# A change to a kernel

A Trainium2 kernel in raw Bass. Each change is traced through the code before it is run; then its result is given, and at the end why.

## The inputs

From the reference program:

~~~python
kernel_name = 'mk_sandwich_d1_jaxref_r8_7fdab2'
_drawn_inputs = setup_inputs
def setup_inputs(seed: int=0):
    np.random.seed(seed)
    _w = jnp.asarray
    def _L0_attn_setup():
        import jax, jax.numpy as jnp
        import numpy as np
        B, T, C, R = (8, 128, 128, 64)
        EPS = 1e-05
        key = jax.random.key(seed)
        ks = jax.random.split(key, 8)
        x = jax.random.normal(ks[0], (B, T, C), dtype=jnp.float32)
        W_attn = jax.random.normal(ks[1], (3 * C, C), dtype=jnp.float32) * 0.02
        W_proj = jax.random.normal(ks[2], (C, C), dtype=jnp.float32) * 0.02
        lora_attn_A = jax.random.normal(ks[3], (C, R), dtype=jnp.float32) * 0.02
        lora_attn_B = jax.random.normal(ks[4], (R, 3 * C), dtype=jnp.float32) * 0.02
        lora_proj_A = jax.random.normal(ks[5], (C, R), dtype=jnp.float32) * 0.02
        lora_proj_B = jax.random.normal(ks[6], (R, C), dtype=jnp.float32) * 0.02
        bn_gamma = jnp.ones((3 * C,), dtype=jnp.float32)
        bn_beta = jnp.zeros((3 * C,), dtype=jnp.float32)
        return {'x': x, 'W_attn': W_attn, 'W_proj': W_proj, 'lora_attn_A': lora_attn_A, 'lora_attn_B': lora_attn_B, 'lora_proj_A': lora_proj_A, 'lora_proj_B': lora_proj_B, 'bn_gamma': bn_gamma, 'bn_beta': bn_beta}
    _L0_attn_in = _L0_attn_setup()
    def _L0_ffn_setup():
        import jax, jax.numpy as jnp
        import numpy as np
        E = 16
        F_C = 2.0
        D = 128
        I = 4 * D
        IS = 2 * D
        B, S = (4, 128)
        key = jax.random.key(seed)
        ks = jax.random.split(key, 8)
        w = 0.02
        return {'hidden_states': jax.random.normal(ks[0], (B, S, D), dtype=jnp.float32), 'gate_w': jax.random.normal(ks[1], (E, D), dtype=jnp.float32) * w, 'Wg': jax.random.normal(ks[2], (E, I, D), dtype=jnp.float32) * w, 'Wu': jax.random.normal(ks[3], (E, I, D), dtype=jnp.float32) * w, 'Wd': jax.random.normal(ks[4], (E, D, I), dtype=jnp.float32) * w, 'Sg': jax.random.normal(ks[5], (IS, D), dtype=jnp.float32) * w, 'Su': jax.random.normal(ks[6], (IS, D), dtype=jnp.float32) * w, 'Sd': jax.random.normal(ks[7], (D, IS), dtype=jnp.float32) * w}
    _L0_ffn_in = _L0_ffn_setup()
    _d = {'L0_attn_x': _L0_attn_in['x'], 'L0_attn_W_attn': _L0_attn_in['W_attn'], 'L0_attn_W_proj': _L0_attn_in['W_proj'], 'L0_attn_lora_attn_A': _L0_attn_in['lora_attn_A'], 'L0_attn_lora_attn_B': _L0_attn_in['lora_attn_B'], 'L0_attn_lora_proj_A': _L0_attn_in['lora_proj_A'], 'L0_attn_lora_proj_B': _L0_attn_in['lora_proj_B'], 'L0_attn_bn_gamma': _L0_attn_in['bn_gamma'], 'L0_attn_bn_beta': _L0_attn_in['bn_beta'], 'L0_ffn_gate_w': _L0_ffn_in['gate_w'], 'L0_ffn_Wg': _L0_ffn_in['Wg'], 'L0_ffn_Wu': _L0_ffn_in['Wu'], 'L0_ffn_Wd': _L0_ffn_in['Wd'], 'L0_ffn_Sg': _L0_ffn_in['Sg'], 'L0_ffn_Su': _L0_ffn_in['Su'], 'L0_ffn_Sd': _L0_ffn_in['Sd']}
    _x0 = _d['L0_attn_x']
    _d['L0_attn_x'] = jax.random.normal(jax.random.fold_in(jax.random.key(seed), 1), (16, 256, 128), dtype=_x0.dtype)
    del _x0
    return _d
def setup_inputs(seed=0):
    import zlib
    import numpy as np
    out = dict(_drawn_inputs(seed))
    spreads = {'L0_attn_bn_gamma': (1.0, 0.2), 'L0_attn_bn_beta': (0.0, 0.1)}
    factors = {}
    for name, (base, spread) in spreads.items():
        noise = np.random.default_rng([zlib.crc32(name.encode()), seed]).standard_normal(out[name].shape)
        drawn = base * np.exp(spread * noise) if base else spread * noise
        out[name] = jnp.asarray(drawn.astype(out[name].dtype))
    for name, factor in factors.items():
        out[name] = (out[name] * factor).astype(out[name].dtype)
    return out
~~~

## The kernel

This version passes the check below. Parts that the changes do not touch are left out, as marked.

~~~python
from contextlib import ExitStack
import concourse.bass as bass
from concourse import mybir
F32 = mybir.dt.float32
BF16 = mybir.dt.bfloat16
F16 = mybir.dt.float16
I32 = mybir.dt.int32
ALU = mybir.AluOpType
ACT = mybir.ActivationFunctionType
AX = mybir.AxisListType.X
P = 128
EPS = 1e-5
MASKED = -1.0e30
ds = bass.ds
def pipeline(eng, body, steps, lo, hi, turn=2):
    for n in range(lo):
        body(n // turn, n % turn)
    with eng.Fori(lo // turn, hi // turn) as h:
        for k in range(turn):
            body(h, k)
    for n in range(hi, steps):
        body(n // turn, n % turn)
def stage(h, k, behind, count, turn=2):
    n = turn * h + k - behind
    if isinstance(n, int) and not 0 <= n < count:
        return None
    return n, h + (k - behind) // turn, (k - behind) % turn
def need(eng, semaphore, value):
    if not isinstance(value, int) or value > 0:
        eng.wait_ge(semaphore, value)
def build(nc, x, low_rank_in, attn_w_in, ffn_w_in, w_experts, out):
    TOK = x.shape[0]
    D = x.shape[1]
    NT = TOK // P
    B = TOK // 256
    R = low_rank_in.shape[0]
    E = w_experts.shape[0]
    CAP = TOK * 2 // E
    NS = CAP // P
    IC = w_experts.shape[2] // (3 * P)
    GU = 2 * IC * P
    SC = (ffn_w_in.shape[1] - E) // (3 * P)
    NG = TOK // 512
    NCH = TOK // P
    ROW = D + E
    DIGITS = 15
    FOUR_BIT = 21
    LEFT = (2 * DIGITS - 2 - FOUR_BIT) // 2 + 1
    UPPER = DIGITS - 8
    SIGNED = 3
    UP64 = 2.0 ** 64
    SCALE = float(D) ** -0.5
    W_UP = 64.0
    assert D == P and CAP == 512 and E * 8 == P and NCH * E == 512 and NG * 2 == DIGITS + 1
    table = nc.dram_tensor("token_table", [TOK, ROW], F32, kind="Internal").ap()
    acc = nc.dram_tensor("ffn_sum", [TOK, D], F32, kind="Internal").ap()
    with ExitStack() as ctx:
        def sb(name, shape, dt=F32):
            return ctx.enter_context(nc.sbuf_tensor(name, shape, dt))
        def sem(name):
            return ctx.enter_context(nc.semaphore(name))
        bank = [ctx.enter_context(nc.psum_tensor(f"bank{i}", [P, 512], F32)) for i in range(8)]
        x_sb = sb("x_sb", [P, NT, D])
        xT = sb("xT", [P, TOK])
        ident = sb("ident", [P, P])
# ... lines 66 to 68 left out
        before = sb("before", [P, P], F16)
# ... lines 70 to 103 left out
        mix = sb("mix", [P, D])
        mix_bias = sb("mix_bias", [P, 1])
        p2T_raw = sb("p2T_raw", [P, D])
        p2T_mean = sb("p2T_mean", [P, 1])
        outw = sb("outw", [P, 2, D])
# ... lines 109 to 116 left out
        vals = sb("vals", [P, 2, 256])
        zT = sb("zT", [P, 2, 256])
        top = sb("top", [P, 2, 2])
        nbias = sb("nbias", [P, 2, 2])
        probs = sb("probs", [P, 2, 384])
        psums = sb("psums", [P, 2, 2])
        rsums = sb("rsums", [P, 2, 2])
        probsT = sb("probsT", [P, 2, 384])
        f = sb("f", [P, 2, 2, D])
        squares = sb("squares", [P, D])
        square_sum = sb("square_sum", [P, 2, 2])
        stat2 = sb("stat2", [P, 2, 2, 6])
        mv2 = sb("mv2", [P, 2, 2, 2])
        veps2 = sb("veps2", [P, 2, 4])
        rstd2 = sb("rstd2", [P, 2, 4])
        xr = sb("xr", [P, 2, 2, D])
        xrT = sb("xrT", [P, 2, 256])
# ... lines 134 to 191 left out
        pool_waited = sem("pool_waited")
# ... lines 193 to 206 left out
        fold_dve = sem("fold_dve")
# ... lines 208 to 210 left out
        z_copied = sem("z_copied")
        scores_done = sem("scores_done")
        max_step = sem("max_step")
        exp_done = sem("exp_done")
        rsums_done = sem("rsums_done")
        probs_turned = sem("probs_turned")
        probsT_ready = sem("probsT_ready")
        xT_now_loaded = [sem(f"xT_now_loaded{i}") for i in range(2)]
        vals_done = sem("vals_done")
        vals_copied = sem("vals_copied")
        f_done = sem("f_done")
        f_ready = sem("f_ready")
        f_squared = sem("f_squared")
        x2_ready = sem("x2_ready")
        x2_stats = sem("x2_stats")
        norm_aggr = sem("norm_aggr")
        norm_var = sem("norm_var")
        f_var = sem("f_var")
        norm_pow = sem("norm_pow")
        xr_less_mean = sem("xr_less_mean")
        xr_ready = sem("xr_ready")
        xr_stored = [sem(f"xr_stored{i}") for i in range(2)]
        xr_turned = sem("xr_turned")
        xrT_ready = sem("xrT_ready")
# ... lines 235 to 286 left out
        fin_ready_pool = sem("fin_ready_pool")
        fin_ready_dve = sem("fin_ready_dve")
        stored = sem("stored")
        PER_MAX, PER_IDX = 3, 4
        FIRST, PER = 12, 3
        SOFT = ((0, 3 * NT // 4), (3 * NT // 4, NT))
        SOFT_STEP = B + 3
        A_STEPS, A_LO, A_HI = B + 7, 8, B - 2
        E_TURN, E_LO, E_HI = 4, 4, E - 4
# ... lines 296 to 300 left out
        def normed(g, i, width):
            return xn[:, ds(g, 1), i, 0:width].rearrange("p a d -> p (a d)")
# ... lines 303 to 313 left out
            def load_now(n, k):
                need(sp, vals_done, n - 1)
                sp.dma_start(xT_now[:, k, :], xT[:, ds(256 * n, 256)]).then_inc(xT_now_loaded[k], 16)
            def body(h, k):
                if s := stage(h, k, -1, B):
                    load_now(s[0], s[2])
                if s := stage(h, k, 4, B):
                    n, _, kk = s
                    sp.wait_ge(xr_ready, n + 1)
                    sp.dma_start(table_v[:, ds(2 * n, 2), 0:D], xr[:, kk, :, :]).then_inc(xr_stored[kk], 16)
                if s := stage(h, k, 5, B):
                    n, _, kk = s
                    sp.wait_ge(xrT_ready, n + 1)
                    sp.dma_start(xT[:, ds(256 * n, 256)], xrT[:, kk, :]).then_inc(xrT_kept[kk], 16)
# ... lines 328 to 341 left out
            def load_gate_up(e, k):
                sp.wait_ge(gu_hi_ready, e - 1)
                sp.wait_ge(gu_lo_ready, e - 1)
                sp.dma_start(w_gu[:, k, :], w_experts[ds(e, 1), :, 0:GU].rearrange("a p n -> p (a n)")
                             ).then_inc(gu_loaded[k], 16)
            def load_down(e, k):
                sp.wait_ge(eo_done, e - 1)
                sp.dma_start(w_down[:, k, :], w_experts[ds(e, 1), :, GU:].rearrange("a p n -> p (a n)")
                             ).then_inc(down_loaded[k], 16)
# ... lines 351 to 370 left out
        def _(pool):
            done = [0]
            def step(ins):
                done[0] += 1
                ins.then_inc(consts_step, 1)
                pool.wait_ge(consts_step, done[0])
            def diagonal(tile, value, base, fill_where=ALU.not_equal):
                return nc.gpsimd.affine_select(out=tile, in_=tile, compare_op=fill_where, fill=value, base=base,
                                               pattern=[[-1, tile.shape[-1]]], channel_multiplier=1)
# ... lines 380 to 383 left out
            step(nc.gpsimd.memset(causal[:], 0.0))
            for lo in (0, 256):
                step(nc.gpsimd.affine_select(out=causal[:, lo:lo + P], in_=causal[:, lo:lo + P], compare_op=ALU.is_ge,
                                             fill=MASKED, base=0, pattern=[[-1, P]], channel_multiplier=1))
            step(nc.gpsimd.memset(ones16[:], 1.0))
            nc.gpsimd.memset(ones[:], 1.0).then_inc(consts_ready, 1)
            def first(h, k):
                if s := stage(h, k, 0, NG):
                    g = s[0]
                    pool.wait_ge(ln1_var, g + 1)
                    need(pool, ln1_done_act, 2 * (g - 1))
                    nc.gpsimd.tensor_tensor(rstd[:, k, :], veps[:, k, :], neg_half[:, :],
                                            ALU.pow).then_inc(ln1_rstd, 1)
# ... lines 397 to 425 left out
            step(nc.gpsimd.memset(scan_keep[:, :, 0:1], 0.0))
            nc.gpsimd.memset(rank_steps[:, :, 32:33], 1.0).then_inc(consts_ready, 1)
            def body(h, k):
                if s := stage(h, k, 4, B):
                    n, hh, kk = s
                    pool.wait_ge(norm_var, n + 2)
                    need(pool, xr_turned, n - 1)
                    need(pool, xr_stored[kk], 16 * hh)
                    nc.gpsimd.tensor_tensor(xr[:, kk, :, :], x_sb[:, ds(2 * n, 2), :],
                                            mv2[:, 1 - kk, :, 0:1].to_broadcast([P, 2, D]),
                                            ALU.subtract).then_inc(xr_less_mean, 1)
                    pool.wait_ge(xr_less_mean, n + 1)
                    pool.wait_ge(norm_pow, n + 2)
                    nc.gpsimd.tensor_tensor(xr[:, kk, :, :], xr[:, kk, :, :],
                                            rstd2[:, 1 - kk, 2:4].unsqueeze(2).to_broadcast([P, 2, D]),
                                            ALU.mult).then_inc(xr_ready, 1)
                if s := stage(h, k, 2, B + 2):
                    n, _, kk = s
                    if not isinstance(n, int) or n < B:
                        pool.wait_ge(f_squared, 2 * n + 2)
                    need(pool, norm_pow, n - 1)
                    pool.sem_inc(pool_waited, 1)
                    nc.gpsimd.tensor_scalar(veps2[:, kk, 0:2], square_sum[:, kk, :], 1.0 / D, EPS, ALU.mult,
                                            ALU.add).then_inc(f_var, 1)
                    pool.wait_ge(f_var, n + 1)
                    pool.wait_ge(norm_var, n + 1)
                    need(pool, xr_ready, n - 2)
                    nc.gpsimd.tensor_tensor(rstd2[:, kk, :], veps2[:, kk, :], neg_half[:, :],
                                            ALU.pow).then_inc(norm_pow, 1)
            pipeline(pool, body, A_STEPS, A_LO, A_HI)
            with pool.Fori(0, NG // 2) as h:
                for k in range(2):
                    g = 2 * h + k
                    for c in range(SC):
                        pool.wait_ge(sh_gelu, SC * g + c + 1)
                        pool.wait_ge(sh_up, SC * g + c + 1)
                        nc.gpsimd.tensor_tensor(shid[:, k, c, :], sgelu[:, c, :], sup[:, c, :],
                                                ALU.mult).then_inc(sh_hid, 1)
            def gather(s):
                n, _, k4 = s
                k = k4 % 2
                pool.wait_ge(score_stored, 16)
                pool.wait_ge(idx_step, PER_IDX * (n + 1))
                need(pool, xg_turned, n - 1)
                need(pool, kept, n - 1)
                pool.sem_inc(pool_waited, 1)
                for t in range(NS):
                    nc.gpsimd.indirect_dma_start(
                        out=xg[:, k, t, :], out_offset=None, in_=table[:, :],
                        in_offset=bass.IndirectOffsetOnAxis(ap=idx_in[:, k4, t:t + 1], axis=0)).then_inc(gathered[k], 16)
# ... lines 476 to 494 left out
            def experts(h, k):
                if s := stage(h, k, -2, E, E_TURN):
                    gather(s)
                if s := stage(h, k, 1, E, E_TURN):
                    scatter(s)
# ... lines 500 to 519 left out
        def _(pe):
# ... lines 521 to 578 left out
            pe.wait_ge(fold_dve, 12)
            nc.tensor.matmul(bank[4][:, 0:1], wns[:, 1, :], bn[:, 7, 0:1], start=True, stop=True).then_inc(fold_pe, 1)
            pe.wait_ge(xT_ready, NG)
            pe.wait_ge(ffn_loaded, 16)
            def body(h, k):
                s0, s1, s2 = stage(h, k, 0, B), stage(h, k, 1, B), stage(h, k, 2, B)
                if s0:
                    n, _, kk = s0
                    sp_bank = bank[1 + kk]
                    need(pe, exp_done, 2 * (n - 1))
                    nc.tensor.matmul(sp_bank[:, 0:384], ident16[:, :], causal[:, :], start=True, stop=False)
                    pe.wait_ge(z_copied, n + 1)
                    nc.tensor.matmul(sp_bank[:, 0:P], zT[:, kk, 0:P], xT[:, ds(256 * n, P)], start=False, stop=False)
                    nc.tensor.matmul(sp_bank[:, P:384], zT[:, kk, P:256], xT[:, ds(256 * n, 256)],
                                     start=False, stop=True).then_inc(scores_done, 1)
                if s2:
                    n, _, kk = s2
                    pe.wait_ge(probsT_ready, n + 1)
                    pe.wait_ge(vals_copied, n + 1)
                    need(pe, f_ready, 2 * n)
                    nc.tensor.matmul(bank[5][:, 0:P], probsT[:, kk, 0:P], vals[:, kk, 0:P], start=True, stop=True)
                    nc.tensor.matmul(bank[5][:, P:256], probsT[:, kk, P:256], vals[:, kk, 0:P],
                                     start=True, stop=False)
                    nc.tensor.matmul(bank[5][:, P:256], probsT[:, kk, 256:384], vals[:, kk, P:256],
                                     start=False, stop=True).then_inc(f_done, 1)
                if s1:
                    n, _, kk = s1
                    pe.wait_ge(exp_done, 2 * n + 2)
                    need(pe, probsT_ready, n)
                    for j in range(3):
                        last = nc.tensor.transpose(bank[3][:, j * P:(j + 1) * P], probs[:, kk, j * P:(j + 1) * P],
                                                   ident[:, :])
                    last.then_inc(probs_turned, 1)
                if s := stage(h, k, -1, B):
                    turn_queries(s[0])
                if s := stage(h, k, 5, B):
                    n, _, kk = s
                    pe.wait_ge(xr_ready, n + 1)
                    need(pe, xrT_ready, n)
                    for j in range(2):
                        last = nc.tensor.transpose(bank[6][:, j * P:(j + 1) * P], xr[:, kk, j, :], ident[:, :])
                    last.then_inc(xr_turned, 1)
                if s0:
                    n, hh, kk = s0
                    if isinstance(n, int) and n == 0:
                        pe.wait_ge(fold_dve, 17)
                    pe.wait_ge(xT_now_loaded[kk], 16 * (hh + 1))
                    need(pe, vals_copied, n)
                    for j in range(2):
                        last = nc.tensor.matmul(bank[4][:, j * P:(j + 1) * P], xT_now[:, kk, j * P:(j + 1) * P],
                                                outw[:, 0, :], start=True, stop=True)
                    last.then_inc(vals_done, 1)
                if s := stage(h, k, 6, B):
                    n, _, kk = s
                    pe.wait_ge(xrT_ready, n + 1)
                    if isinstance(n, int) and 2 * n >= SOFT[1][0]:
                        pe.wait_ge(z_copied, B)
                        logits, m = bank[0], n - SOFT[1][0] // 2
                    else:
                        logits, m = bank[7], n
                    for j in range(2):
                        last = nc.tensor.matmul(logits[:, ds(2 * E * m + E * j, E)], xrT[:, kk, j * P:(j + 1) * P],
                                                gate[:, :], start=True, stop=True)
                    last.then_inc(logits_done, 1)
            def turn_queries(n):
                need(pe, z_copied, n)
                nc.tensor.matmul(bank[0][:, 0:256], mix[:, :], xT[:, ds(256 * n, 256)],
                                 start=True, stop=True).then_inc(z_done, 1)
            pe.wait_ge(fold_dve, 14)
            turn_queries(0)
            nc.tensor.matmul(bank[6][:, 0:D], bv_wide[:, :], p2T[:, :], start=True, stop=True).then_inc(fold_pe, 1)
            pipeline(pe, body, A_STEPS, A_LO, A_HI)
            for p in range(2):
# ... lines 652 to 659 left out
            def out_half(g, a):
                if a == 0:
                    pe.wait_ge(sh_hid, SC * (g + 1))
                    need(pe, sh_out_copied, g)
                for j in range(2 * a, 2 * a + 2):
                    for c in range(SC):
                        last = nc.tensor.matmul(bank[5][:, j * D:(j + 1) * D],
                                                shid[:, g % 2, c, j * P:(j + 1) * P], sd[:, c, :],
                                                start=c == 0, stop=c == SC - 1)
                if a == 1:
                    last.then_inc(sh_out_done, 1)
            def sum_counts(i):
                pe.wait_ge(counted, i + 1)
                if i >= SIGNED:
                    pe.wait_ge(counted_act, i - SIGNED + 1)
                nc.tensor.matmul(bank[6][:, 0:7], same_expert[:, :], count[:, :],
                                 start=True, stop=True).then_inc(counts_summed, 1)
# ... lines 677 to 711 left out
            def look_up(s):
                n, _, k = s
                pe.wait_ge(started_ready, n + 1)
                need(pe, idx_step, PER_IDX * n)
                for t in range(NS):
                    last = nc.tensor.matmul(bank[0][:, t * 33:t * 33 + 33], started[:, k % 2, t * P:(t + 1) * P],
                                            rank_steps[:, ds(n, 1), :].rearrange("p a j -> p (a j)"),
                                            start=True, stop=True)
                last.then_inc(looked_up, 1)
            def turn_tokens(s):
                n, h, k = s
                pe.wait_ge(gathered[k % 2], 16 * NS * (2 * h + k // 2 + 1))
                need(pe, xgT_lo_ready, n)
                for t in range(NS):
                    last = nc.tensor.transpose(bank[1][:, t * P:(t + 1) * P], xg[:, k % 2, t, 0:D], ident[:, :])
                last.then_inc(xg_turned, 1)
            def product(dst, k, c):
                cols = slice(c * P, (c + 1) * P)
                nc.tensor.matmul(dst, w_gu_hi[:, k, cols], xgT_hi[:, k, :], start=True, stop=False)
                nc.tensor.matmul(dst, w_gu_hi[:, k, cols], xgT_lo[:, k, :], start=False, stop=False)
                return nc.tensor.matmul(dst, w_gu_lo[:, k, cols], xgT_hi[:, k, :], start=False, stop=True)
            def gate_up(s, c):
                n, _, k = s
                if c == 0:
                    pe.wait_ge(gu_lo_ready, n + 1)
                    pe.wait_ge(gu_hi_ready, n + 1)
                    pe.wait_ge(xgT_hi_ready, n + 1)
                    pe.wait_ge(xgT_lo_ready, n + 1)
                need(pe, gelu_done, IC * n + c - 1)
                product(bank[2 + c % 2][:, :], k % 2, c).then_inc(gate_done, 1)
                need(pe, hid_done, IC * n + c - 1)
                product(bank[4 + c % 2][:, :], k % 2, IC + c).then_inc(up_done, 1)
# ... lines 744 to 781 left out
        def _(act):
# ... lines 783 to 801 left out
            def first_norm(h, k):
# ... lines 803 to 811 left out
                if s := stage(h, k, 1, NG):
                    g, _, kk = s
                    act.wait_ge(ln1_turned, g + 1)
                    nc.scalar.activation(xT[:, ds(512 * g, 512)], bank[kk][:, :], ACT.Copy).then_inc(xT_ready, 1)
                    if isinstance(g, int) and g < 2:
                        prepare(g + 1)
            pipeline(act, first_norm, NG + 1, 4, NG)
            def body(h, k):
                s0 = stage(h, k, 0, B)
                if s := stage(h, k, 1, B):
                    n, _, kk = s
                    act.wait_ge(probs_turned, n + 1)
                    need(act, f_done, n - 1)
                    nc.scalar.activation(probsT[:, kk, :], bank[3][:, 0:384], ACT.Copy).then_inc(probsT_ready, 1)
                if s := stage(h, k, -1, B):
                    copy_queries(s[0], s[2])
                if s0:
                    n, _, kk = s0
                    act.wait_ge(max_step, PER_MAX * (n + 1))
                    need(act, probs_turned, n - 1)
                    need(act, rsums_done, n - 1)
                    for j, (lo, hi) in enumerate(((0, P), (P, 384))):
                        nc.scalar.activation(probs[:, kk, lo:hi], bank[1 + kk][:, lo:hi], ACT.Exp,
                                             bias=nbias[:, kk, j:j + 1], scale=SCALE,
                                             accum_out=psums[:, kk, j:j + 1]).then_inc(exp_done, 1)
                    act.wait_ge(vals_done, n + 1)
                    need(act, f_done, n - 1)
                    nc.scalar.activation(vals[:, kk, :], bank[4][:, 0:256], ACT.Copy).then_inc(vals_copied, 1)
                if s := stage(h, k, 5, B):
                    n, hh, kk = s
                    act.wait_ge(xr_turned, n + 1)
                    need(act, logits_done, n - 1)
                    need(act, xrT_kept[kk], 16 * hh)
                    nc.scalar.activation(xrT[:, kk, :], bank[6][:, 0:256], ACT.Copy).then_inc(xrT_ready, 1)
                if s := stage(h, k, 2, B):
                    n, _, kk = s
                    act.wait_ge(f_ready, 2 * (n + 1))
                    need(act, f_var, n - 1)
                    for j in range(2):
                        need(act, f_squared, 2 * n + j)
                        nc.scalar.activation(squares[:, :], f[:, kk, j, :], ACT.Square,
                                             accum_out=square_sum[:, kk, j:j + 1]).then_inc(f_squared, 1)
                if isinstance(h, int) and 2 * h + k == SOFT_STEP:
                    soft_exponents(0)
            def soft_exponents(p):
                act.wait_ge(soft_dve[p], 2)
                lo, hi = SOFT[p]
                nc.scalar.activation(logit[:, lo:hi, :], logit[:, lo:hi, :], ACT.Exp).then_inc(soft_exp[p], 1)
            def copy_queries(n, k):
                act.wait_ge(z_done, n + 1)
                need(act, scores_done, n - 1)
                nc.scalar.activation(zT[:, k, :], bank[0][:, 0:256], ACT.Identity,
                                     bias=mix_bias[:, 0:1]).then_inc(z_copied, 1)
            act.wait_ge(fold_dve, 15)
            copy_queries(0, 0)
            pipeline(act, body, A_STEPS, A_LO, A_HI)
            soft_exponents(1)
            act.wait_ge(score_turned, 1)
            nc.scalar.activation(by_expert[:, :], bank[0][:, :], ACT.Copy).then_inc(by_expert_ready, 1)
            def count_signs(i):
                k = i % 2
                act.wait_ge(search_step, FIRST + PER * i)
                nc.scalar.activation(below[:, :], cand[:, k, 3:4].bitcast(F32), ACT.Copy, scale=UP64).then_inc(below_ready, 1)
                act.wait_ge(below_ready, i - SIGNED + 1)
                nc.scalar.activation(signs[:, :], by_expert[:, :], ACT.Sign, bias=below[:, 0:1],
                                     scale=UP64 * (1.0 - 2.0 ** -24), accum_out=count[:, 2:3]).then_inc(counted_act, 1)
# ... lines 878 to 894 left out
            def weights_hi(s):
                n, h, k4 = s
                k = k4 % 2
                act.wait_ge(gu_loaded[k], 16 * (2 * h + k4 // 2 + 1))
                need(act, up_done, IC * (n - 1))
                nc.scalar.activation(w_gu_hi[:, k, :], w_gu[:, k, :], ACT.Copy, scale=W_UP).then_inc(gu_hi_ready, 1)
            def tokens_hi(s):
                n, _, k = s
                act.wait_ge(xg_turned, n + 1)
                need(act, up_done, IC * (n - 1))
                nc.scalar.activation(xgT_hi[:, k % 2, :], bank[1][:, :], ACT.Copy).then_inc(xgT_hi_ready, 1)
            def experts(h, k):
                this, following = stage(h, k, 0, E, E_TURN), stage(h, k, -1, E, E_TURN)
                def gelus(c):
                    n = this[0]
                    act.wait_ge(gate_done, IC * n + c + 1)
                    need(act, hid_done, IC * n + c - 1)
                    nc.scalar.activation(gelu[:, c % 2, :], bank[2 + c % 2][:, :], ACT.Gelu,
                                         scale=1.0 / W_UP).then_inc(gelu_done, 1)
# ... lines 914 to 928 left out
            def last_norm(h, k):
                g, _, kk = stage(h, k, 0, NG)
                act.wait_ge(fin_shift, g + 1)
                for i in range(4):
                    v = acc_sb[:, ds(4 * g + i, 1), :].rearrange("p a d -> p (a d)")
                    nc.scalar.activation(v, v, ACT.Identity, bias=shiftm[:, kk, i:i + 1],
                                         scale=rstd[:, kk, i:i + 1]).then_inc(fin_normed, 1)
            pipeline(act, last_norm, NG, 2, NG)
        @block.vector
        def _(dve):
# ... lines 939 to 958 left out
            def shift_and_norm(g, k, i):
                if i == 0:
                    dve.wait_ge(ln1_rstd, g + 1)
                    need(dve, ln1_done_act, 2 * (g - 1))
                    nc.vector.scalar_tensor_tensor(out=shiftm[:, k, :], in0=mv[:, k, :, 0], scalar=-1.0,
                                                   in1=rstd[:, k, :], op0=ALU.mult, op1=ALU.mult).then_inc(ln1_shift, 1)
                nc.vector.tensor_scalar(normed(g, i, D), x_sb[:, ds(4 * g + i, 1), :].rearrange("p a d -> p (a d)"),
                                        mv[:, k, i, 0:1], rstd[:, k, i:i + 1], ALU.subtract,
                                        ALU.mult).then_inc(ln1_done, 1)
# ... lines 968 to 986 left out
            dve.wait_ge(fold_dve, 3)
            nc.vector.tensor_tensor(bn[:, 1, :], bn[:, 0, :], bn[:, 0, :], ALU.mult).then_inc(fold_dve, 1)
            dve.wait_ge(fold_pe, 3)
            dve.wait_ge(fold_dve, 4)
            nc.vector.tensor_tensor(bn[:, 2, :], bank[5][:, 0:3], bn[:, 1, :], ALU.subtract).then_inc(fold_dve, 1)
            dve.wait_ge(fold_dve, 5)
            nc.vector.tensor_scalar(bn[:, 3, :], bn[:, 2, :], 0.0, EPS, ALU.max, ALU.add).then_inc(fold_dve, 1)
            dve.wait_ge(fold_pow, 1)
            nc.vector.tensor_tensor(bn[:, 5, :], bn[:, 4, :], gamma[:, :], ALU.mult).then_inc(fold_dve, 1)
            dve.wait_ge(fold_dve, 7)
            for j in range(2):
                nc.vector.tensor_scalar(wns[:, j, :], wn[:, j, :], bn[:, 5, j:j + 1], None, ALU.mult).then_inc(fold_dve, 1)
            nc.vector.tensor_tensor(bn[:, 6, :], bn[:, 0, :], bn[:, 5, :], ALU.mult).then_inc(fold_dve, 1)
            nc.vector.tensor_scalar(wns[:, 2, :], wn[:, 2, :], bn[:, 5, 2:3], None, ALU.mult).then_inc(fold_dve, 1)
            dve.wait_ge(fold_dve, 10)
            nc.vector.tensor_tensor(bn[:, 7, :], beta[:, :], bn[:, 6, :], ALU.subtract).then_inc(fold_dve, 1)
            dve.wait_ge(fold_dve, 12)
            nc.vector.tensor_copy(bv_wide[:, :], bn[:, 7, 2:3].to_broadcast([P, P])).then_inc(fold_dve, 1)
            dve.wait_ge(fold_pe, 4)
            nc.vector.tensor_copy(mix[:, :], bank[3][:, 0:D]).then_inc(fold_dve, 1)
            dve.wait_ge(fold_pe, 6)
            nc.vector.tensor_copy(mix_bias[:, :], bank[4][:, 0:1]).then_inc(fold_dve, 1)
            nc.vector.tensor_copy(outw[:, 0, :], bank[5][:, 0:D]).then_inc(fold_dve, 1)
            dve.wait_ge(fold_pe, 7)
            nc.vector.tensor_copy(outw[:, 1, :], bank[6][:, 0:D]).then_inc(fold_dve, 1)
            dve.wait_ge(fold_dve, 17)
            def body(h, k):
                if s := stage(h, k, 1, B):
                    n, _, kk = s
                    dve.wait_ge(exp_done, 2 * n + 2)
                    need(dve, f_ready, 2 * (n - 1))
                    nc.vector.reciprocal(rsums[:, kk, :], psums[:, kk, :]).then_inc(rsums_done, 1)
                if s := stage(h, k, 0, B):
                    n, _, kk = s
                    dve.wait_ge(scores_done, n + 1)
                    for j, (lo, hi) in enumerate(((0, P), (P, 384))):
                        nc.vector.tensor_reduce(top[:, kk, j:j + 1], bank[1 + kk][:, lo:hi], AX,
                                                ALU.max).then_inc(max_step, 1)
                    dve.wait_ge(max_step, PER_MAX * n + 2)
                    nc.vector.tensor_scalar(nbias[:, kk, :], top[:, kk, :], -SCALE, None, ALU.mult).then_inc(max_step, 1)
                if s := stage(h, k, 2, B):
                    n, _, kk = s
                    dve.wait_ge(f_done, n + 1)
                    dve.wait_ge(rsums_done, n + 1)
                    for j in range(2):
                        nc.vector.scalar_tensor_tensor(
                            out=f[:, kk, j, :], in0=bank[5][:, j * D:(j + 1) * D], scalar=rsums[:, kk, j:j + 1],
                            in1=outw[:, 1, :], op0=ALU.mult, op1=ALU.add).then_inc(f_ready, 1)
                if s := stage(h, k, 3, B):
                    n, _, kk = s
                    dve.wait_ge(norm_pow, n + 1)
                    for j in range(2):
                        xt = x_sb[:, ds(2 * n + j, 1), :].rearrange("p a d -> p (a d)")
                        nc.vector.scalar_tensor_tensor(out=xt, in0=f[:, kk, j, :], scalar=rstd2[:, kk, j:j + 1],
                                                       in1=xt, op0=ALU.mult, op1=ALU.add).then_inc(x2_ready, 1)
                    for j in range(2):
                        dve.wait_ge(x2_ready, 2 * n + 1 + j)
                        dve.sem_inc(dve_waited, 1)
                        nc.vector.bn_stats(stat2[:, 1 - kk, j, :],
                                           x_sb[:, ds(2 * n + j, 1), :].rearrange("p a d -> p (a d)")).then_inc(x2_stats, 1)
                if s := stage(h, k, 2, B + 2):
                    n, _, kk = s
                    if not isinstance(n, int) or 0 < n <= B:
                        dve.wait_ge(x2_stats, 2 * n)
                    need(dve, xr_less_mean, n - 2)
                    dve.sem_inc(dve_waited, 1)
                    for j in range(2):
                        nc.vector.bn_aggr(mv2[:, kk, j, :], stat2[:, kk, j, :]).then_inc(norm_aggr, 1)
                    dve.wait_ge(norm_aggr, 2 * n + 2)
                    need(dve, norm_pow, n - 1)
                    nc.vector.tensor_scalar(veps2[:, kk, 2:4], mv2[:, kk, :, 1], EPS, None, ALU.add).then_inc(norm_var, 1)
                if isinstance(h, int) and 2 * h + k == SOFT_STEP:
                    soft_less_max(0)
                if isinstance(h, int) and 2 * h + k == SOFT_STEP + 1:
                    soft_divide(0)
            def soft_less_max(p):
                lo, hi = SOFT[p]
                dve.wait_ge(logits_done, hi // 2)
                lg = bank[(7, 0)[p]][:, 0:(hi - lo) * E].rearrange("p (t e) -> p t e", e=E)
                nc.vector.tensor_reduce(rmax[:, lo:hi], lg, AX, ALU.max).then_inc(soft_dve[p], 1)
                dve.wait_ge(soft_dve[p], 1)
                nc.vector.tensor_tensor(logit[:, lo:hi, :], lg, rmax[:, lo:hi].unsqueeze(2).to_broadcast([P, hi - lo, E]),
                                        ALU.subtract).then_inc(soft_dve[p], 1)
            def soft_divide(p):
                lo, hi = SOFT[p]
                dve.wait_ge(soft_exp[p], 1)
                nc.vector.tensor_reduce(rsum[:, lo:hi], logit[:, lo:hi, :], AX, ALU.add).then_inc(soft_dve[p], 1)
                dve.wait_ge(soft_dve[p], 3)
                nc.vector.reciprocal(rinv[:, lo:hi], rsum[:, lo:hi]).then_inc(soft_dve[p], 1)
                dve.wait_ge(soft_dve[p], 4)
                nc.vector.tensor_tensor(score[:, lo:hi, :], logit[:, lo:hi, :],
                                        rinv[:, lo:hi].unsqueeze(2).to_broadcast([P, hi - lo, E]),
                                        ALU.mult).then_inc(soft_dve[p], 1)
            pipeline(dve, body, A_STEPS, A_LO, A_HI)
            soft_less_max(1)
            soft_divide(1)
            dve.wait_ge(consts_ready, 2)
            nc.vector.tensor_scalar(digit_clamped[:, :, :], digit_shift[:, :, :], 0.0, None, ALU.max).then_inc(search_step, 1)
            dve.wait_ge(search_step, 1)
            nc.vector.tensor_tensor(digit_bits[:, :, :], digits[:, :, :], digit_clamped[:, :, :],
# ... lines 1087 to 1147 left out
                def flat(a):
                    return a[:, :, :].rearrange("p e j -> p (e j)")
# ... lines 1150 to 1170 left out
            def start_slots(s):
                n, _, k = s
                need(dve, looked_up, n - 1)
                nc.vector.tensor_scalar(started[:, k % 2, :], slot_row[:, :], first_rank[:, ds(n, 1)], None,
                                        ALU.is_ge).then_inc(started_ready, 1)
# ... lines 1176 to 1187 left out
            def keep_scores(s):
                n, h, k4 = s
                dve.wait_ge(gathered[k4 % 2], 16 * NS * (2 * h + k4 // 2 + 1))
                need(dve, eo_scaled, 2 * (n - 3))
                nc.vector.tensor_scalar(weight[:, k4, :].unsqueeze(2), xg[:, k4 % 2, :, ds(D + n, 1)], 1.0 / W_UP, None,
                                        ALU.mult).then_inc(kept, 1)
            def weights_lo(s):
                n, _, k4 = s
                k = k4 % 2
                dve.wait_ge(gu_hi_ready, n + 1)
                need(dve, up_done, IC * (n - 1))
                nc.vector.scalar_tensor_tensor(out=w_gu_lo[:, k, :], in0=w_gu[:, k, :], scalar=W_UP,
                                               in1=w_gu_hi[:, k, :], op0=ALU.mult,
                                               op1=ALU.subtract).then_inc(gu_lo_ready, 1)
            def tokens_lo(s):
                n, _, k4 = s
                k = k4 % 2
                dve.wait_ge(xgT_hi_ready, n + 1)
                need(dve, up_done, IC * (n - 1))
                nc.vector.tensor_tensor(xgT_lo[:, k, :], bank[1][:, :], xgT_hi[:, k, :],
                                        ALU.subtract).then_inc(xgT_lo_ready, 1)
# ... lines 1209 to 1230 left out
                def hidden(c):
                    if this:
                        n, _, kk = this
                        if c == 0:
                            need(dve, eo_done, n - 1)
                        dve.wait_ge(gelu_done, IC * n + c + 1)
                        dve.wait_ge(up_done, IC * n + c + 1)
                        nc.vector.tensor_tensor(hid[:, kk % 2, c, :], gelu[:, c % 2, :], bank[4 + c % 2][:, :],
                                                ALU.mult).then_inc(hid_done, 1)
# ... lines 1240 to 1281 left out
            def last_shift(g, k):
                dve.wait_ge(fin_pow, g + 1)
                need(dve, fin_normed, 4 * (g - 1))
                nc.vector.scalar_tensor_tensor(out=shiftm[:, k, :], in0=mv[:, k, :, 0], scalar=-1.0, in1=rstd[:, k, :],
                                               op0=ALU.mult, op1=ALU.mult).then_inc(fin_shift, 1)
            def last_add(g):
                dve.wait_ge(fin_normed, 4 * g + 4)
                t = ds(4 * g + 2, 2)
                nc.vector.tensor_tensor(x_sb[:, t, :], x_sb[:, t, :], acc_sb[:, t, :], ALU.add).then_inc(fin_ready_dve, 1)
# ... lines 1291 to 1298 left out
def kernel(**inputs):
# ... lines 1300 to 1319 left out
    args = {k: nc.dram_tensor(f"in_{k}", v.shape, mybir.dt.from_np(v.dtype), kind="ExternalInput").ap()
            for k, v in arrays.items()}
    out = nc.dram_tensor("out", (x.shape[0] * x.shape[1], d), F32, kind="ExternalOutput").ap()
# ... lines 1323 to 1326 left out
~~~

## The check

Each version is built for the chip and then run in the instruction-level simulator with its race detector on. The run must end, and the outputs must be finite and agree with the reference within bounds. A version can fail by a data race, a semaphore race, a deadlock, NaN or inf, wrong values, a read of memory that it has not written, or a refusal by the build. The simulator fills memory that was never written with NaN and refuses most reads of bytes that still belong to an earlier tile.

## Change 1, to the kernel above

~~~diff
--- before.py
+++ after.py
@@ -117,12 +117,10 @@
         vals = sb("vals", [P, 2, 256])
         zT = sb("zT", [P, 2, 256])
         top = sb("top", [P, 2, 2])
-        nbias = sb("nbias", [P, 2, 2])
         probs = sb("probs", [P, 2, 384])
         psums = sb("psums", [P, 2, 2])
-        rsums = sb("rsums", [P, 2, 2])
+        eps_psum2 = sb("eps_psum2", [P, 2, 2])
         probsT = sb("probsT", [P, 2, 384])
-        f = sb("f", [P, 2, 2, D])
         squares = sb("squares", [P, D])
         square_sum = sb("square_sum", [P, 2, 2])
         stat2 = sb("stat2", [P, 2, 2, 6])
@@ -212,14 +210,13 @@
         scores_done = sem("scores_done")
         max_step = sem("max_step")
         exp_done = sem("exp_done")
-        rsums_done = sem("rsums_done")
+        psums_squared = sem("psums_squared")
         probs_turned = sem("probs_turned")
         probsT_ready = sem("probsT_ready")
         xT_now_loaded = [sem(f"xT_now_loaded{i}") for i in range(2)]
         vals_done = sem("vals_done")
         vals_copied = sem("vals_copied")
         f_done = sem("f_done")
-        f_ready = sem("f_ready")
         f_squared = sem("f_squared")
         x2_ready = sem("x2_ready")
         x2_stats = sem("x2_stats")
@@ -287,7 +284,7 @@
         fin_ready_pool = sem("fin_ready_pool")
         fin_ready_dve = sem("fin_ready_dve")
         stored = sem("stored")
-        PER_MAX, PER_IDX = 3, 4
+        PER_MAX, PER_IDX = 2, 4
         FIRST, PER = 12, 3
         SOFT = ((0, 3 * NT // 4), (3 * NT // 4, NT))
         SOFT_STEP = B + 3
@@ -384,7 +381,7 @@
             step(nc.gpsimd.memset(causal[:], 0.0))
             for lo in (0, 256):
                 step(nc.gpsimd.affine_select(out=causal[:, lo:lo + P], in_=causal[:, lo:lo + P], compare_op=ALU.is_ge,
-                                             fill=MASKED, base=0, pattern=[[-1, P]], channel_multiplier=1))
+                                             fill=-MASKED, base=0, pattern=[[-1, P]], channel_multiplier=1))
             step(nc.gpsimd.memset(ones16[:], 1.0))
             nc.gpsimd.memset(ones[:], 1.0).then_inc(consts_ready, 1)
             def first(h, k):
@@ -426,6 +423,13 @@
             step(nc.gpsimd.memset(scan_keep[:, :, 0:1], 0.0))
             nc.gpsimd.memset(rank_steps[:, :, 32:33], 1.0).then_inc(consts_ready, 1)
             def body(h, k):
+                if s := stage(h, k, 1, B):
+                    n, _, kk = s
+                    pool.wait_ge(exp_done, 2 * n + 2)
+                    need(pool, f_var, n - 1)
+                    nc.gpsimd.scalar_tensor_tensor(out=eps_psum2[:, kk, :], in0=psums[:, kk, :], scalar=EPS,
+                                                   in1=psums[:, kk, :], op0=ALU.mult,
+                                                   op1=ALU.mult).then_inc(psums_squared, 1)
                 if s := stage(h, k, 4, B):
                     n, hh, kk = s
                     pool.wait_ge(norm_var, n + 2)
@@ -443,11 +447,13 @@
                     n, _, kk = s
                     if not isinstance(n, int) or n < B:
                         pool.wait_ge(f_squared, 2 * n + 2)
-                    need(pool, norm_pow, n - 1)
-                    pool.sem_inc(pool_waited, 1)
-                    nc.gpsimd.tensor_scalar(veps2[:, kk, 0:2], square_sum[:, kk, :], 1.0 / D, EPS, ALU.mult,
-                                            ALU.add).then_inc(f_var, 1)
-                    pool.wait_ge(f_var, n + 1)
+                        pool.wait_ge(psums_squared, n + 1)
+                        need(pool, norm_pow, n - 1)
+                        pool.sem_inc(pool_waited, 1)
+                        nc.gpsimd.scalar_tensor_tensor(out=veps2[:, kk, 0:2], in0=square_sum[:, kk, :], scalar=1.0 / D,
+                                                       in1=eps_psum2[:, kk, :], op0=ALU.mult,
+                                                       op1=ALU.add).then_inc(f_var, 1)
+                        pool.wait_ge(f_var, n + 1)
                     pool.wait_ge(norm_var, n + 1)
                     need(pool, xr_ready, n - 2)
                     nc.gpsimd.tensor_tensor(rstd2[:, kk, :], veps2[:, kk, :], neg_half[:, :],
@@ -595,11 +601,12 @@
                     n, _, kk = s2
                     pe.wait_ge(probsT_ready, n + 1)
                     pe.wait_ge(vals_copied, n + 1)
-                    need(pe, f_ready, 2 * n)
-                    nc.tensor.matmul(bank[5][:, 0:P], probsT[:, kk, 0:P], vals[:, kk, 0:P], start=True, stop=True)
-                    nc.tensor.matmul(bank[5][:, P:256], probsT[:, kk, P:256], vals[:, kk, 0:P],
+                    need(pe, x2_ready, 2 * (n - 1))
+                    of = 256 * kk
+                    nc.tensor.matmul(bank[5][:, of:of + P], probsT[:, kk, 0:P], vals[:, kk, 0:P], start=True, stop=True)
+                    nc.tensor.matmul(bank[5][:, of + P:of + 256], probsT[:, kk, P:256], vals[:, kk, 0:P],
                                      start=True, stop=False)
-                    nc.tensor.matmul(bank[5][:, P:256], probsT[:, kk, 256:384], vals[:, kk, P:256],
+                    nc.tensor.matmul(bank[5][:, of + P:of + 256], probsT[:, kk, 256:384], vals[:, kk, P:256],
                                      start=False, stop=True).then_inc(f_done, 1)
                 if s1:
                     n, _, kk = s1
@@ -829,14 +836,11 @@
                     n, _, kk = s0
                     act.wait_ge(max_step, PER_MAX * (n + 1))
                     need(act, probs_turned, n - 1)
-                    need(act, rsums_done, n - 1)
+                    need(act, psums_squared, n - 1)
                     for j, (lo, hi) in enumerate(((0, P), (P, 384))):
                         nc.scalar.activation(probs[:, kk, lo:hi], bank[1 + kk][:, lo:hi], ACT.Exp,
-                                             bias=nbias[:, kk, j:j + 1], scale=SCALE,
+                                             bias=top[:, kk, j:j + 1], scale=-1.0,
                                              accum_out=psums[:, kk, j:j + 1]).then_inc(exp_done, 1)
-                    act.wait_ge(vals_done, n + 1)
-                    need(act, f_done, n - 1)
-                    nc.scalar.activation(vals[:, kk, :], bank[4][:, 0:256], ACT.Copy).then_inc(vals_copied, 1)
                 if s := stage(h, k, 5, B):
                     n, hh, kk = s
                     act.wait_ge(xr_turned, n + 1)
@@ -845,11 +849,11 @@
                     nc.scalar.activation(xrT[:, kk, :], bank[6][:, 0:256], ACT.Copy).then_inc(xrT_ready, 1)
                 if s := stage(h, k, 2, B):
                     n, _, kk = s
-                    act.wait_ge(f_ready, 2 * (n + 1))
+                    act.wait_ge(f_done, n + 1)
                     need(act, f_var, n - 1)
                     for j in range(2):
                         need(act, f_squared, 2 * n + j)
-                        nc.scalar.activation(squares[:, :], f[:, kk, j, :], ACT.Square,
+                        nc.scalar.activation(squares[:, :], bank[5][:, 256 * kk + j * D:256 * kk + (j + 1) * D], ACT.Square,
                                              accum_out=square_sum[:, kk, j:j + 1]).then_inc(f_squared, 1)
                 if isinstance(h, int) and 2 * h + k == SOFT_STEP:
                     soft_exponents(0)
@@ -1003,41 +1007,36 @@
             dve.wait_ge(fold_dve, 12)
             nc.vector.tensor_copy(bv_wide[:, :], bn[:, 7, 2:3].to_broadcast([P, P])).then_inc(fold_dve, 1)
             dve.wait_ge(fold_pe, 4)
-            nc.vector.tensor_copy(mix[:, :], bank[3][:, 0:D]).then_inc(fold_dve, 1)
+            nc.vector.tensor_scalar(mix[:, :], bank[3][:, 0:D], -SCALE, None, ALU.mult).then_inc(fold_dve, 1)
             dve.wait_ge(fold_pe, 6)
-            nc.vector.tensor_copy(mix_bias[:, :], bank[4][:, 0:1]).then_inc(fold_dve, 1)
+            nc.vector.tensor_scalar(mix_bias[:, :], bank[4][:, 0:1], -SCALE, None, ALU.mult).then_inc(fold_dve, 1)
             nc.vector.tensor_copy(outw[:, 0, :], bank[5][:, 0:D]).then_inc(fold_dve, 1)
             dve.wait_ge(fold_pe, 7)
             nc.vector.tensor_copy(outw[:, 1, :], bank[6][:, 0:D]).then_inc(fold_dve, 1)
             dve.wait_ge(fold_dve, 17)
             def body(h, k):
-                if s := stage(h, k, 1, B):
-                    n, _, kk = s
-                    dve.wait_ge(exp_done, 2 * n + 2)
-                    need(dve, f_ready, 2 * (n - 1))
-                    nc.vector.reciprocal(rsums[:, kk, :], psums[:, kk, :]).then_inc(rsums_done, 1)
                 if s := stage(h, k, 0, B):
                     n, _, kk = s
                     dve.wait_ge(scores_done, n + 1)
+                    need(dve, exp_done, 2 * (n - 1))
                     for j, (lo, hi) in enumerate(((0, P), (P, 384))):
                         nc.vector.tensor_reduce(top[:, kk, j:j + 1], bank[1 + kk][:, lo:hi], AX,
-                                                ALU.max).then_inc(max_step, 1)
-                    dve.wait_ge(max_step, PER_MAX * n + 2)
-                    nc.vector.tensor_scalar(nbias[:, kk, :], top[:, kk, :], -SCALE, None, ALU.mult).then_inc(max_step, 1)
-                if s := stage(h, k, 2, B):
+                                                ALU.min).then_inc(max_step, 1)
+                if s := stage(h, k, 1, B):
                     n, _, kk = s
-                    dve.wait_ge(f_done, n + 1)
-                    dve.wait_ge(rsums_done, n + 1)
-                    for j in range(2):
-                        nc.vector.scalar_tensor_tensor(
-                            out=f[:, kk, j, :], in0=bank[5][:, j * D:(j + 1) * D], scalar=rsums[:, kk, j:j + 1],
-                            in1=outw[:, 1, :], op0=ALU.mult, op1=ALU.add).then_inc(f_ready, 1)
+                    dve.wait_ge(vals_done, n + 1)
+                    need(dve, f_done, n - 1)
+                    nc.vector.tensor_tensor(vals[:, kk, :].rearrange("p (j d) -> p j d", d=D),
+                                            bank[4][:, 0:256].rearrange("p (j d) -> p j d", d=D),
+                                            outw[:, 1, :].unsqueeze(1).to_broadcast([P, 2, D]),
+                                            ALU.add).then_inc(vals_copied, 1)
                 if s := stage(h, k, 3, B):
                     n, _, kk = s
                     dve.wait_ge(norm_pow, n + 1)
                     for j in range(2):
                         xt = x_sb[:, ds(2 * n + j, 1), :].rearrange("p a d -> p (a d)")
-                        nc.vector.scalar_tensor_tensor(out=xt, in0=f[:, kk, j, :], scalar=rstd2[:, kk, j:j + 1],
+                        nc.vector.scalar_tensor_tensor(out=xt, in0=bank[5][:, 256 * kk + j * D:256 * kk + (j + 1) * D],
+                                                       scalar=rstd2[:, kk, j:j + 1],
                                                        in1=xt, op0=ALU.mult, op1=ALU.add).then_inc(x2_ready, 1)
                     for j in range(2):
                         dve.wait_ge(x2_ready, 2 * n + 1 + j)
~~~

### Trace

**Step 1. The hunks.**
- Buffers: `nbias`, `rsums` and `f` go, and `eps_psum2` [P,2,2] arrives.
- Semaphores: `rsums_done` and `f_ready` go, and `psums_squared` arrives.
- `PER_MAX` goes from 3 to 2.
- `causal` is filled with `-MASKED` = +1e30.
- Pool stage 1: new EPS·psums² into `eps_psum2`.
- Pool stage 2: `veps2[:, kk, 0:2]` uses `eps_psum2`, now only for n < B.
- PE s2: writes `bank[5]` at `of = 256 * kk`, and waits `x2_ready` 2(n-1).
- ACT exp: bias `top`, scale -1, wait on `psums_squared`. The `vals` copy goes.
- ACT Square: reads `bank[5]` directly after `f_done`.
- DVE fold: `mix` and `mix_bias` times -SCALE.
- DVE body: the reciprocal and `nbias` go, and the reduce becomes min with an `exp_done` wait. `vals` is made here with `outw[:, 1, :]` added, the `f` block goes, and x2 reads `bank[5]`.

Sizes: TOK = 4096, NT = 32, B = 16, steps = 23.

**Step 2. Is the sign change right?** With `mix` and `mix_bias` both scaled by -SCALE, `zT` holds the negated scaled query, so the bank holds -s. The mask adds +1e30. The min gives -max(s), and exp(-1·(-s) + (-max)) = exp(s - max). Masked columns give exp(-1e30) = 0. The matmul of `zT` with xT is linear, so the bias term is scaled once. The values hold.

**Step 3. Is normalisation preserved?** `outw[:, 1, :]` comes from `bv_wide` × `p2T`. `bv_wide` is one column broadcast, so every row of the product is equal. Then Σp(v+b) = S·f, where S is the sum in `psums`. veps = mean(S²f²) + EPS·S² = S²(mean f² + EPS), and its power -1/2 is rstd/S. The x2 product S·f·rstd/S is f·rstd. This agrees with the old algebra.

**Step 4. `psums`, `eps_psum2`, `top`.** Exp n writes `psums[kk]` after `psums_squared` n-1, so Pool has read the sums of n-2. Pool n writes `eps_psum2[kk]` after `f_var` n-1, when veps n-2 has read it. The veps instruction waits `psums_squared` n+1. `top[kk]` is rewritten after `exp_done` 2(n-1), when both exps of n-2 are finished. ACT waits `max_step` 2(n+1), which is both mins of n. For n=2 these counts are 1, 1, 3, 2 and 6. All are ordered.

**Step 5. The tail of Pool stage 2.** For n = 16 and 17 the veps write is skipped. The pow reads `veps2[:, kk, 0:2]` left from n = 14 and 15, which is written memory, and `wait_ge(norm_var, n + 1)` covers the other half. The removed `norm_pow` wait guarded the skipped write, and before the pow stage 4 of the same step already waits `norm_pow` n. `f_var` ends at 16; the printed waits ask at most 15.

**Step 6. `vals` on DVE.** At step n+1 DVE waits `vals_done` n+1 and `f_done` n-1, so f of n-2 has read the slot. It has one PSUM input and one SBUF input, fp32 out, which is legal for VectorE. PE waits `vals_copied` n before rewriting `bank[4]`, and n+1 before f n. Both remain.

**Step 7. Is there a cycle?** Take step 10.
- PE: scores 10, then f 8, needing `probsT_ready` 9 and `vals_copied` 9 (both from step 9) and `x2_ready` 14 (x2 of 6, DVE step 9).
- DVE: min 10 needs scores 10, which PE issues first. Vals 9 needs `vals_done` 10 from PE step 9. x2 7 needs `norm_pow` 8, made by Pool step 9 from `f_squared` 16 (ACT step 9) and `norm_var` 8 (DVE step 9).
- ACT Square 8 needs f 8, `f_var` 7 (Pool step 8) and its own earlier Squares.

First trips: at n=0 and n=1 `need` drops the zero counts. Last: f 15 needs `x2_ready` 28, x2 of 13 at step 16, and PE reaches f 15 at step 17. No cycle shows.

**Step 8. Half reuse inside `bank[5]`.** f n overwrites the columns of n-2. `x2_ready` 2(n-1) means both x2 reads of n-2 are finished, and those followed `norm_pow` n-1, hence `f_var` and both Squares of n-2. The same bytes are therefore ordered. A `start=True` clears bits of the whole bank, but the other half's group is already complete (PE is in order), so no sum is lost.

**Step 9. Does anything keep the engines apart in the bank itself?** Both halves, columns 0:256 and 256:512, lie in one 2 KiB bank over all four quadrants. The Trainium skill's PSUM page says two different engines on the same bank and quadrant at once collide even at disjoint columns, reads against reads included, and that guarding must be by bank × quadrant.

Take f 9 (kk=1, columns 256:512) against readers of f 8 (columns 0:256). Before f 9, PE waits `probsT_ready` 10, `vals_copied` 10 and `x2_ready` 16 (x2 of 7).
- ACT makes probsT 9 at the head of step 10, before Square 8 at the end of that step. `probsT_ready` 10 says nothing of Square 8.
- `vals_copied` 10 is DVE step 10, before x2 7 there. `x2_ready` 16 covers x2 of 7 only, and x2 7 depends on Square 7, not Square 8.
- x2 8 is issued at DVE step 11, where PE issues f 9, with no wait either way.

PE's indirect waits add nothing: its earlier `xr_ready` waits at step 10 (n=5) and the scores 11 wait `exp_done` 20 cover exp 9, which ACT issues before Square 8. So f 9's write is unordered with Square 8 and x2 8.

**Step 10. Readers against readers.** Square 9 waits `f_done` 10, `f_var` 8 and `f_squared`. x2 8 waits `norm_pow` 9. Neither waits for the other, so ACT and DVE may read `bank[5]` together. In the old code PE waited `f_ready` 2n, full consumption of the previous f, and ACT read SBUF `f`, so only DVE read the bank. The old logits also go to `bank[0]` for the last quarter although 512 columns would fit in `bank[7]`, separating the DVE softmax read from PE writes.

**Step 11. Remaining places.** Pool's new `scalar_tensor_tensor` has SBUF operands only, so memory is legal; the Trainium skill does not say whether Pool takes that opcode. After the loop, `out_half` writes `bank[5]` after `sh_hid`, which Pool makes after its pow of n=16, behind `x2_stats` 32, so the x2 reads are finished. Lines 652 to 659 are unseen. SBUF shrinks.

**Step 12. Weighing.** Values, counts and byte-level reuse hold. The fault is `bank[5]` shared in halves by PE, ACT and DVE with nothing ordering f n against Square and x2 of n-1, from n=1 on. The forecast is a PSUM bank conflict, reported as a race. The remaining doubt is whether the detector works by bank or only by bytes; on bytes alone the version would pass.

Verdict before the run: it fails with a data race (chance of passing: 27 in 100).

### Result

The version was refused by the build.

~~~text
ValueError: I-484: Engine Pool is invalid for TensorScalarPtr instruction. Must be DVE. A scalar_tensor_tensor runs only on the Vector engine (DVE), and the compiler refuses the program. Use nc.vector.scalar_tensor_tensor
  line 367, in build: @block.gpsimd
  line 461, in _: pipeline(pool, body, A_STEPS, A_LO, A_HI)
  line 17, in pipeline: body(n // turn, n % turn)
  line 430, in body: nc.gpsimd.scalar_tensor_tensor(out=eps_psum2[:, kk, :], in0=psums[:, kk, :], scalar=EPS,
~~~

## Trying a fix

The message says that Pool cannot run `scalar_tensor_tensor`; line 430 is the change's `eps_psum2` instruction. Its `veps2[:, kk, 0:2]` instruction in Pool stage 2 is the same slip. To stay on Pool, the repair must form EPS·psums² and the variance from operations that Pool already uses. Two ordered instructions on `psums_squared` give the first, so its counts double. `scale=SCALE` in Square puts 1/D into `square_sum`, since SCALE² = 1/D, and leaves a plain add. Pool keeps the work, so DVE's order stays. Behind this lies step 9's fault: `need(pe, x2_ready, 2 * (n - 1))` lets f n write `bank[5]` while Square and x2 of n-1 read it. Waiting for 2n orders both, and Square n behind x2 n-1, because x2 n-1 follows its Squares through `norm_pow`.

~~~diff
--- before.py
+++ after.py
@@ -428,7 +428,10 @@
                     pool.wait_ge(exp_done, 2 * n + 2)
                     need(pool, f_var, n - 1)
-                    nc.gpsimd.scalar_tensor_tensor(out=eps_psum2[:, kk, :], in0=psums[:, kk, :], scalar=EPS,
-                                                   in1=psums[:, kk, :], op0=ALU.mult,
-                                                   op1=ALU.mult).then_inc(psums_squared, 1)
+                    need(pool, psums_squared, 2 * n)
+                    nc.gpsimd.tensor_scalar(eps_psum2[:, kk, :], psums[:, kk, :], EPS, None,
+                                            ALU.mult).then_inc(psums_squared, 1)
+                    pool.wait_ge(psums_squared, 2 * n + 1)
+                    nc.gpsimd.tensor_tensor(eps_psum2[:, kk, :], eps_psum2[:, kk, :], psums[:, kk, :],
+                                            ALU.mult).then_inc(psums_squared, 1)
                 if s := stage(h, k, 4, B):
                     n, hh, kk = s
@@ -448,10 +451,9 @@
                     if not isinstance(n, int) or n < B:
                         pool.wait_ge(f_squared, 2 * n + 2)
-                        pool.wait_ge(psums_squared, n + 1)
+                        pool.wait_ge(psums_squared, 2 * n + 2)
                         need(pool, norm_pow, n - 1)
                         pool.sem_inc(pool_waited, 1)
-                        nc.gpsimd.scalar_tensor_tensor(out=veps2[:, kk, 0:2], in0=square_sum[:, kk, :], scalar=1.0 / D,
-                                                       in1=eps_psum2[:, kk, :], op0=ALU.mult,
-                                                       op1=ALU.add).then_inc(f_var, 1)
+                        nc.gpsimd.tensor_tensor(veps2[:, kk, 0:2], square_sum[:, kk, :], eps_psum2[:, kk, :],
+                                                ALU.add).then_inc(f_var, 1)
                         pool.wait_ge(f_var, n + 1)
                     pool.wait_ge(norm_var, n + 1)
@@ -602,5 +604,5 @@
                     pe.wait_ge(probsT_ready, n + 1)
                     pe.wait_ge(vals_copied, n + 1)
-                    need(pe, x2_ready, 2 * (n - 1))
+                    need(pe, x2_ready, 2 * n)
                     of = 256 * kk
                     nc.tensor.matmul(bank[5][:, of:of + P], probsT[:, kk, 0:P], vals[:, kk, 0:P], start=True, stop=True)
@@ -837,5 +839,5 @@
                     act.wait_ge(max_step, PER_MAX * (n + 1))
                     need(act, probs_turned, n - 1)
-                    need(act, psums_squared, n - 1)
+                    need(act, psums_squared, 2 * (n - 1))
                     for j, (lo, hi) in enumerate(((0, P), (P, 384))):
                         nc.scalar.activation(probs[:, kk, lo:hi], bank[1 + kk][:, lo:hi], ACT.Exp,
@@ -854,5 +856,5 @@
                     for j in range(2):
                         need(act, f_squared, 2 * n + j)
-                        nc.scalar.activation(squares[:, :], bank[5][:, 256 * kk + j * D:256 * kk + (j + 1) * D], ACT.Square,
+                        nc.scalar.activation(squares[:, :], bank[5][:, 256 * kk + j * D:256 * kk + (j + 1) * D], ACT.Square, scale=SCALE,
                                              accum_out=square_sum[:, kk, j:j + 1]).then_inc(f_squared, 1)
                 if isinstance(h, int) and 2 * h + k == SOFT_STEP:
~~~

Pool keeps only `tensor_scalar` and `tensor_tensor`, and every `psums_squared` wait counts two per n. The new PE wait asks for x2 n-1 at DVE step n+2; its inputs come from f n-1 and earlier work, and `vals` n+1 ahead of it needs only `f_done` n and `vals_done` n+2, so no cycle appears. What remains is a fault hidden by the refusal, such as the negated mask or a left-out user of a changed buffer. Passing looks likely. Chance of passing: 80 in 100.

The patched version passed the check.

The run confirms that the opcodes left on Pool build and that values and order pass; the patched version was not run on a chip. For the check, the patch cures the refusal. `need(pool, psums_squared, 2 * n)` adds order that the two `eps_psum2` slots do not need. `need(pe, x2_ready, 2 * n)` gives up the overlap of f n with x2 of n-1, though not the change's aim. No run tested it alone, so it is not proven.

## Why change 1 failed

The deciding rule comes from the message: `scalar_tensor_tensor` belongs to the Vector engine, and Pool is refused it whatever the operands. The passing code was protected because its printed `scalar_tensor_tensor` calls are all `nc.vector`. No semaphore count or PSUM bank plays a part in the refusal.

On a chip. The build refuses this version, so no program exists and nothing reaches a chip.

The trace in hindsight. Step 11 went wrong. It reached "Pool's new `scalar_tensor_tensor`", judged the operands by memory only, left the opcode's legality open and moved on. Step 12 then left that doubt out and named the bank detector as the only remaining one. The printed passing code held a warning: every printed `scalar_tensor_tensor` in it is `nc.vector`, while Pool's printed arithmetic in the loops is `tensor_tensor` and `tensor_scalar`. That is evidence, not proof; the rule itself comes from the message. Step 12's claim that on bytes alone the version would pass is false, since the build refuses it. Step 5 also miscounts when it says that the printed waits on `f_var` ask at most 15: Pool's own `pool.wait_ge(f_var, n + 1)` asks 16 at n = 15. The slip is harmless, because the count does reach 16.

The second fault, in steps 9 and 10, survives a recount: f 9 waits `x2_ready` 16, which covers neither Square 8 nor x2 8, and all touch `bank[5]`. No run had it without the refusal, so whether the check would report it stays open. In the patched version f 9 waits `x2_ready` 18, which covers x2 8 and, through `norm_pow` 9, both Squares of 8.

To carry over. When a change moves arithmetic to Pool, check each opcode against the engine before tracing its order: `scalar_tensor_tensor` is refused there, while the patched version builds with `tensor_scalar` and `tensor_tensor`. An opcode whose legality stays open belongs in the final ranking, beside any race.
